# A change to a kernel

A Trainium2 kernel in Tile. Each change is traced through the code before it is run; then its result is given, and at the end why.

## The inputs

From the reference program:

~~~python
kernel_name = 'mk_prb_d1_jaxref_r4_bec8d0'
~~~

The reference program's inputs, by name, type and shape:

~~~text
L0_attn_x: float32 [4, 2048, 256]
L0_attn_Wq: float32 [256, 1024]
L0_attn_Wk: float32 [256, 1024]
L0_attn_Wv: float32 [256, 512]
L0_attn_Wo: float32 [512, 256]
L0_attn_Wg: float32 [256, 8]
L0_attn_bg: float32 [8]
L0_attn_Wog: float32 [256, 512]
L0_ffn_gate_w: float32 [64, 256]
L0_ffn_gate_bias: float32 [64]
L0_ffn_w_gate: float32 [64, 256, 128]
L0_ffn_w_up: float32 [64, 256, 128]
L0_ffn_w_down: float32 [64, 128, 256]
~~~

## The kernel

This version passes the check below. Parts that the changes do not touch are left out, as marked.

~~~python
from contextlib import ExitStack
import concourse.bass as bass
import concourse.tile as tile
from concourse import mybir
from concourse.masks import make_identity
from concourse._compat import with_exitstack
F32 = mybir.dt.float32
F32R = mybir.dt.float32r
F16 = mybir.dt.float16
BF16 = mybir.dt.bfloat16
I32 = mybir.dt.int32
AF = mybir.ActivationFunctionType
ALU = mybir.AluOpType
AX = mybir.AxisListType
PSUM = bass.MemoryType.PSUM
DRAM = bass.MemoryType.DRAM
P = 128
NT = 8192
NTL = NT // 128
D = 256
SEQ = 2048
H, DK, DV = 8, 128, 64
E, CAP, I = 64, 256, 128
G, TG, K = 8, 4, 8
SCALE = 2.5
GATE_NORM = 16.0
EPS = 1e-5
RT = 4
RB = RT * P
NB = NT // RB
S = 256
NS = NT // S
NCK = S // P
XW = D + E
ROWS = NT + P
UMIN = -40.0
# ... lines 37 to 51 stand in the diff
AHEAD = 2
EXPERTS = 4.7
def bc(ap, axis, n):
    a = ap.unsqueeze(axis)
    shape = list(a.shape)
    shape[axis] = n
    return a.to_broadcast(shape)
@with_exitstack
def gla_moe_kernel(ctx: ExitStack, tc: tile.TileContext, x, Wq, Wk, Wv, Wo, Wg, bg, Wog,
                   gate_wT, gate_bias, w_gate, w_up, w_down, out):
    nc = tc.nc
    xf = x.flatten_outer_dims()
    of = out.flatten_outer_dims()
    const = ctx.enter_context(tc.tile_pool(name="const", bufs=1))
    wts = ctx.enter_context(tc.tile_pool(name="wts", bufs=1))
    dram = ctx.enter_context(tc.tile_pool(name="dram", bufs=1, space=DRAM))
# ... lines 68 to 79 stand in the diff
    tmpc = setup.enter_context(tc.tile_pool(name="tmpc", bufs=1))
    ones = tmpc.tile([P, P], F32, name="ones")
    nc.vector.memset(ones, 1.0)
    u_le = const.tile([P, P], F32, name="u_le")
    nc.gpsimd.affine_select(out=u_le, in_=ones, pattern=[[1, P]], compare_op=ALU.is_ge,
                            fill=0.0, base=0, channel_multiplier=-1)
# ... lines 86 to 114 stand in the diff
    sq = const.tile([P, 6], F32, name="sq")
    nc.vector.memset(sq, 0.0)
    fit = const.tile([P, 6], F32, name="fit")
    unfit = const.tile([P, 6], F32, name="unfit")
    undo = const.tile([P, 1], F32, name="undo")
    def squares(j, t):
        n = t.shape[1] * t.shape[2]
        junk = stg1.tile([P, n], BF16, tag="junk", name="junk")
        nc.scalar.activation(junk, t.rearrange("p c n -> p (c n)"), AF.Square, accum_out=sq[:, j:j + 1])
    def fit_scales(js, tot):
        n = js.stop - js.start
        n2 = stg1.tile([P, n], F32, tag="n2", name="n2")
        nc.vector.tensor_reduce(n2, tot, axis=AX.X, op=ALU.add)
        y = stg1.tile([P, n], I32, tag="y", name="y")
        nc.vector.tensor_scalar(y, n2.bitcast(I32), 24, None, ALU.logical_shift_right)
        nc.vector.tensor_scalar(fit[:, js].bitcast(I32), y, -2.0 ** 23, 204 * 2.0 ** 23, ALU.mult, ALU.add)
        nc.vector.tensor_scalar(unfit[:, js].bitcast(I32), y, 2.0 ** 23, 40 * 2.0 ** 23, ALU.mult, ALU.add)
    def fit_small(j0, j1):
        js = slice(j0, j1)
        tot = ps["pj"].tile([P, j1 - j0], F32, tag="pj", name="tot")
        for k, u in enumerate((u_le, u_gt)):
# ... lines 136 to 138 left out
    def load_weight(name, j, w, n, pause=False):
        parts = []
        for i, c in enumerate(range(0, n, 512)):
            staged[0] += 1
            pool, tag = ((qk, "k"), (qk, "qt"), (ktp, "kt"))[staged[0] % 3]
            t = pool.tile([P, 2, 512], F32, tag=tag, name=f"{name}_f{i}")
            parts.append((slice(c, c + 512), t))
            def load(t=t, c=c):
                nc.sync.dma_start(out=t, in_=w.rearrange("(c p) n -> p c n", p=P)[:, :, c:c + 512])
            if not (pause and c):
                load()
        hl = tuple(wts.tile([P, 2, n], F16, name=f"{name}_{k}") for k in "hl")
        raw[name] = (j, parts) + hl
        return load
    def fit_weight(name):
# ... lines 154 to 160 stand in the diff
                                               stop=(i + c == len(parts))).ins
        fit_scales(slice(j, j + 1), tot)
    def split(hi, lo, t, scale):
        return (nc.scalar.activation(hi, t, AF.Copy, scale=scale).ins,
                nc.vector.scalar_tensor_tensor(lo, in0=t, scalar=scale, in1=hi,
                                               op0=ALU.mult, op1=ALU.subtract).ins)
    def split_weight(name, half=None):
        j, parts, hi, lo = raw[name]
        for i, (cs_, t) in enumerate(parts):
            if half in (None, i):
                made["hi " + name], made["lo " + name] = split(hi[:, :, cs_], lo[:, :, cs_], t, fit[:, j:j + 1])
        if half != 1:
            wparts[name] = (hi, lo)
    def split_wo(t):
        nc.vector.tensor_tensor(undo, unfit[:, WQ:WQ + 1], unfit[:, WK:WK + 1], ALU.mult)
        nc.vector.tensor_tensor(undo, undo, unfit[:, WV:WV + 1], ALU.mult)
        nc.vector.tensor_scalar(undo, undo, 0.5 / (QFIT * KFIT * VFIT), None, ALU.mult)
        hi = wts.tile([P, 4, D], F32R, name="wo_h")
        lo = wts.tile([P, 4, D], F32R, name="wo_l")
        split(hi, lo, t, undo)
        wparts["wo"] = (hi, lo)
        yield True
# ... lines 183 to 193 stand in the diff
    ps = {}
    def share_banks(n):
        if ps:
            ps.pop("stack").close()
        ps["stack"] = ctx.enter_context(ExitStack())
        ps["pj"] = ps["stack"].enter_context(tc.tile_pool(name=f"ps_pj{n}", bufs=n, space=PSUM))
        ps["mo"] = ps["stack"].enter_context(tc.tile_pool(name=f"ps_mo{n}", bufs=6 - n, space=PSUM))
    share_banks(4)
    def product(out_, a, b, first=True, last=True):
        nc.tensor.matmul(out_, lhsT=a[0], rhs=b[0], start=first, stop=False)
        nc.tensor.matmul(out_, lhsT=a[0], rhs=b[1], start=False, stop=False)
        return nc.tensor.matmul(out_, lhsT=a[1], rhs=b[0], start=False, stop=last).ins
    routing = ExitStack()
    r2 = routing.enter_context(tc.tile_pool(name="r2", bufs=2))
    r3 = routing.enter_context(tc.tile_pool(name="r3", bufs=3))
    dk = routing.enter_context(tc.tile_pool(name="dk", bufs=1))
    t5 = routing.enter_context(tc.tile_pool(name="t5", bufs=4))
# ... lines 211 to 216 stand in the diff
    sloti = r1.tile([P, 2], I32, name="sloti")
    nc.gpsimd.iota(sloti, pattern=[[P, 2]], base=0, channel_multiplier=1)
    nc.vector.tensor_copy(slot, sloti)
    srowi = r1.tile([P, CAP], I32, name="srowi")
    nc.gpsimd.iota(srowi, pattern=[[1, CAP]], base=0, channel_multiplier=0)
    nc.vector.tensor_copy(srow, srowi)
    nc.gpsimd.memset(cex, 0.0)
    for t in dd_t:
        nc.gpsimd.memset(t, 0.0)
        nc.gpsimd.memset(t[0:NTL, :, P:], float(P))
        nc.gpsimd.memset(t[0:1, :, P:], 0.0)
    zcnt = r1.tile([E, P], F16, name="zcnt")
    nc.vector.memset(zcnt, 0.0)
    lastc = r1.tile([E, NTL + 1], F16, name="lastc")
    nc.vector.memset(lastc[:, 0:1], 0.0)
    tri = r1.tile([P, G, G], F32, name="tri")
    nc.vector.memset(tri, 1.0)
    nc.gpsimd.affine_select(out=tri, in_=tri,
                            pattern=[[1, G], [-1, G]], compare_op=ALU.is_gt,
                            fill=0.0, base=0, channel_multiplier=0)
# ... lines 237 to 244 stand in the diff
        xt = r2.tile([P, RT, D], F32, name="xt")
        src = xf[rows, :].rearrange("(t p) d -> p t d", p=P)
        n = 2 if b == 0 else RT
        for t in range(0, RT, n):
            nc.sync.dma_start(out=xt[:, t:t + n], in_=src[:, t:t + n])
        batch[b] = {"xt": xt}
    def front(b):
        rows = slice(b * RB, (b + 1) * RB)
        xt = batch[b].pop("xt")
        st = r2.tile([P, RT, 6], F32, name="st")
        mv = r2.tile([P, RT, 2], F32, name="mv")
        for t in range(RT):
            nc.vector.bn_stats(out=st[:, t, :], in_=xt[:, t, :])
        for t in range(RT):
            nc.vector.bn_aggr(out=mv[:, t, :], in_=st[:, t, :])
        va = r2.tile([P, RT], F32, name="va")
        nc.vector.tensor_scalar(va, mv[:, :, 1], EPS, XFIT ** -2, ALU.add, ALU.mult)
        yi = r2.tile([P, RT], I32, name="yi")
        nc.vector.tensor_scalar(yi, va.bitcast(I32), 1, None, ALU.logical_shift_right)
        rstd = r2.tile([P, RT], F32, name="rstd")
        nc.vector.tensor_scalar(rstd.bitcast(I32), yi, -1.0, float(0x5f3759df), ALU.mult, ALU.add)
        yield True
        nt = r2.tile([P, RT], F32, name="nt")
        nb = r2.tile([P, RT], F32, name="nb")
        x16 = r1.tile([P, RT, 2, D], F16, name="x16")
        flat = x16.rearrange("p t a d -> p t (a d)")
        xT = r2.tile([P, RT, 2, 2, P], F16, name="xT")
        if b < 2:
            for _ in range(3):
                nc.vector.tensor_tensor(nt, rstd, rstd, ALU.mult)
                nc.vector.scalar_tensor_tensor(nt, in0=nt, scalar=-0.5, in1=va, op0=ALU.mult, op1=ALU.mult)
                nc.vector.scalar_tensor_tensor(rstd, in0=nt, scalar=1.5, in1=rstd, op0=ALU.add, op1=ALU.mult)
            nc.vector.scalar_tensor_tensor(nb, in0=mv[:, :, 0], scalar=-1.0, in1=rstd,
                                           op0=ALU.mult, op1=ALU.mult)
        else:
            for _ in range(3):
                nc.gpsimd.tensor_tensor(nt, rstd, rstd, ALU.mult)
                nc.gpsimd.tensor_tensor(nt, nt, va, ALU.mult)
                nc.gpsimd.tensor_scalar(nt, nt, -0.5, 1.5, ALU.mult, ALU.add)
                nc.gpsimd.tensor_tensor(rstd, rstd, nt, ALU.mult)
            nc.gpsimd.tensor_tensor(nb, mv[:, :, 0], rstd, ALU.mult)
            nc.gpsimd.tensor_scalar(nb, nb, -1.0, None, ALU.mult)
        if b < 2:
            for t in range(RT):
                made["hi"] = nc.scalar.activation(x16[:, t, 0, :], xt[:, t, :], AF.Identity,
                                                  bias=nb[:, t:t + 1], scale=rstd[:, t:t + 1]).ins
                xn = t5.tile([P, D], F32, tag="t5", name="xn")
                nc.vector.tensor_scalar(xn, xt[:, t, :], rstd[:, t:t + 1], nb[:, t:t + 1], ALU.mult, ALU.add)
                made["xn"] = nc.vector.tensor_tensor(x16[:, t, 1, :], xn, x16[:, t, 0, :], ALU.subtract).ins
        else:
            yield True
            for t in range(RT):
                nc.scalar.activation(xt[:, t, :], xt[:, t, :], AF.Identity,
                                     bias=nb[:, t:t + 1], scale=rstd[:, t:t + 1])
            yield True
            nc.scalar.copy(x16[:, :, 0, :], xt)
            nc.gpsimd.tensor_tensor(x16[:, :, 1, :], xt, x16[:, :, 0, :], ALU.subtract)
        n = 2 if b == 0 else RT
        for t in range(0, RT, n):
            made["xT"] = nc.sync.dma_start(
                out=xT[:, t:t + n].rearrange("p t a c i -> p (t a c) i"),
                in_=flat[:, t:t + n].rearrange("p t k -> p (t k)"), transpose=True).ins
        nc.sync.dma_start(out=xw_d[rows, 0:D].rearrange("(t p) d -> p t d", p=P),
                          in_=flat.bitcast(F32))
        yield True
        stored = nc.sync.dma_start(out=xT_d[b], in_=xT)
        with tc.issue_after(stored.ins):
            nc.sync.dma_start(out=of[rows, :], in_=xf[rows, :])
        batch[b]["xT"] = xT
        if 0 < b < NB - 1:
            load_x(b + 1)
        for _ in range(6 if b > 2 else 1):
            yield True
        lg = ps["mo"].tile([P, RT, E + H], F32, tag="mo", name="lg")
        for t in range(RT):
# ... lines 320 to 326 stand in the diff
        sc = r3.tile([P, RT, E], F32, name="sc")
        nc.scalar.activation(sc, lg[:, :, 0:E], AF.Sigmoid, scale=unfit[:, GATE:GATE + 1])
        batch[b]["sc"] = sc
        yield True
# ... lines 331 to 385 stand in the diff
        sfc = r1.tile([P, RT * G, G], F32, name="sfc")
        nc.gpsimd.tensor_tensor(sfc.rearrange("p (t g) k -> p t (g k)", t=RT), sc,
                                bc(gbias, 1, RT), ALU.add)
        h1 = r1.tile([P, RT * G, 4], F32, name="h1")
        l1 = r1.tile([P, RT * G, 4], F32, name="l1")
        nc.vector.tensor_tensor(h1, sfc[:, :, 0:4], sfc[:, :, 4:8], ALU.max)
        nc.vector.tensor_tensor(l1, sfc[:, :, 0:4], sfc[:, :, 4:8], ALU.min)
        hi, lo = h1, l1
        for n in (2, 1):
            h2 = r1.tile([P, RT * G, n], F32, name=f"h2_{n}")
            m2 = r1.tile([P, RT * G, n], F32, name=f"m2_{n}")
            l2 = r1.tile([P, RT * G, n], F32, name=f"l2_{n}")
# ... lines 398 to 402 left out
        gs = r1.tile([P, RT, G], F32, name="gs")
        nc.vector.tensor_tensor(gs.rearrange("p t g -> p (t g)"), hi[:, :, 0], lo[:, :, 0], ALU.add)
        yield True
        ga = bc(gs, 2, G)
        gb = bc(gs, 3, G)
# ... lines 408 to 411 left out
        nc.gpsimd.tensor_tensor(ce, ce, bc(tri, 1, RT), ALU.mult)
        nc.gpsimd.tensor_tensor(cg, cg, ce, ALU.add)
        rank = r1.tile([P, RT * G], F32, name="rank")
        nc.vector.tensor_reduce(rank, cg.rearrange("p t a b -> p (t a) b"), AX.X, ALU.add)
        gm = r1.tile([P, RT * G], F32, name="gm")
        nc.vector.tensor_scalar(gm, rank, TG - 0.5, None, ALU.is_lt)
        pen = r1.tile([P, RT * G], F32, name="pen")
        nc.vector.tensor_scalar(pen, gm, BIG, -BIG, ALU.mult, ALU.add)
        tmp = t5.tile([P, RT * G, G], F32, tag="t5", name="tmp")
        nc.gpsimd.tensor_tensor(tmp, sfc, bc(gm, 2, G), ALU.mult)
        nc.gpsimd.tensor_tensor(tmp, tmp, bc(pen, 2, G), ALU.add)
        yield True
        tmf = tmp.rearrange("p (t g) k -> p t (g k)", t=RT)
        m8 = r1.tile([P, RT, 8], F32, name="m8")
        rep = t5.tile([P, RT, E], F32, tag="t5", name="rep")
# ... lines 427 to 431 left out
        sel = r2.tile([P, RT, E], BF16, name="sel")
        nc.vector.tensor_tensor(sel, tmf, rep, ALU.not_equal)
        yield True
        cp = ps["mo"].tile([E, RT, P], F32, tag="mo", name="cp")
# ... lines 436 to 439 left out
        seen = r2.tile([E, 1], F32, name="seen")
        cr = r2.tile([E, RT, P], F16, name="cr")
# ... lines 442 to 444 left out
        else:
            nc.vector.tensor_scalar(seen, cp[:, RT - 1, P - 1:P], batch["seen"], None, ALU.add)
            nc.vector.tensor_scalar(cr, cp, batch["seen"], FULL, ALU.add, ALU.min)
        batch["seen"] = seen
        nc.gpsimd.tensor_copy(lastc[:, 1 + b * RT:1 + (b + 1) * RT], cr[:, :, P - 1])
        nc.sync.dma_start(
            out=cnt_d[(1 + b * RT) * E:(1 + (b + 1) * RT) * E, :].rearrange("(t e) i -> e t i", e=E), in_=cr)
        yield True
        ws = t5.tile([P, RT, E], F32, tag="t5", name="ws")
        nc.gpsimd.tensor_tensor(ws, sc, sel, ALU.mult)
        wsum = r1.tile([P, RT], F32, name="wsum")
        nc.vector.tensor_reduce(wsum, ws, AX.X, ALU.add)
        nc.vector.tensor_scalar(wsum, wsum, 1e-20, XFIT ** 2 / (SCALE * 0.5), ALU.add, ALU.mult)
        wr = r1.tile([P, RT], F32, name="wr")
        nc.vector.reciprocal(wr, wsum)
        nc.gpsimd.tensor_tensor(ws, ws, bc(wr, 2, E), ALU.mult)
        nc.sync.dma_start(out=xw_d[rows, D:XW].rearrange("(t p) e -> p t e", p=P), in_=ws)
        yield True
        del batch[b]
        yield True
    def lists():
        lct = ps["mo"].tile([NTL, E], F16, tag="mo", name="lct")
        nc.tensor.transpose(lct, lastc[:, 0:NTL], identh[0:E, 0:E])
        nc.vector.tensor_copy(cex[0:NTL], lct)
        yield True
    moe = {}
    def in_turn(issue):
        with tc.issue_after(moe["turn"]) if "turn" in moe else ExitStack():
            moe["turn"] = issue().ins
        return moe["turn"]
    def steps(g):
        both = []
        for t in range(2):
            c = moe["m1"].tile([NTL, NF, P], F16, name=f"c{t}")
            nc.sync.dma_start(out=c, in_=cnt_d[t * E:(t + NTL) * E, :].rearrange(
                "(t e) i -> t e i", e=E)[:, g * NF:(g + 1) * NF, :])
            both.append(c)
        nc.vector.tensor_tensor(dd_t[g % 2][0:NTL, :, 0:P], both[1], both[0], ALU.subtract)
    def find(e):
        m2 = moe["m2"]
        before = m2.tile([P, CAP], F16, name="before")
        nc.vector.tensor_scalar(before, srow, cex[:, e:e + 1], None, ALU.is_ge)
        row = ps["mo"].tile([P, 2, P + 1], F32, tag="mo", name="row")
# ... lines 488 to 492 left out
        for f in range(2):
            nc.vector.tensor_scalar(le_[:, f], row[:, f, 0:P], slot[:, f:f + 1], None, ALU.is_le, ALU.add,
                                    accum_out=place[:, f:f + 1])
        nc.vector.tensor_tensor(idx[:, e], row[:, :, P], place, ALU.add)
    def look(e):
        if e < E:
# ... lines 499 to 501 left out
    def fetch(e):
        xe = moe["w4"].tile([P, 2, XW], F32, name="xe", bufs=5)
# ... lines 504 to 507 left out
        return dict(xe=xe)
    def expert_weights(e, m):
        w = moe["w4"].tile([P, 6, I], F32, name="w", bufs=3)
# ... lines 511 to 514 left out
    def expert_in(e, m):
        xt = ps["mo"].tile([P, 2, 2, 2, P], F16, tag="mo", name="xet")
# ... lines 517 to 522 left out
        w3, m1 = moe["w3"], moe["m1"]
# ... lines 524 to 530 left out
        m.update(wh=wh, wl=wl, xh=xh, xl=xl)
        moe["late"].append((nc.vector, wl, m["w"], wh))
    def expert_mid(e, m):
        wh, wl, xh, xl = m["wh"], m["wl"], m["xh"], m["xl"]
        gu = ps["mo"].tile([P, 2, CAP], F32, tag="mo", name="gu")
# ... lines 536 to 539 left out
        hs = moe["m1"].tile([P, CAP], F32, name="hs")
        nc.scalar.activation(hs, gu[:, 0, :], AF.Tanh, scale=0.5 / XFIT)
        nc.vector.scalar_tensor_tensor(hs, in0=hs, scalar=1.0, in1=gu[:, 0, :],
                                       op0=ALU.add, op1=ALU.mult)
        nc.vector.tensor_tensor(hs, hs, gu[:, 1, :], ALU.mult)
        m["hs"] = hs
    def expert_split(e, m):
        hh = moe["m2"].tile([P, CAP], F32R, name="hh")
        hl = moe["m2"].tile([P, CAP], F32R, name="hl")
        nc.scalar.copy(hh, m["hs"])
        moe["late"].append((nc.vector, hl, m["hs"], hh))
        m["h"] = (hh, hl)
    def expert_out(e, m):
        wh, wl = (m[k][:, 4:6].rearrange("p c i -> p (c i)") for k in ("wh", "wl"))
        hh, hl = m["h"]
        yp = ps["mo"].tile([P, 2, D], F32, tag="mo", name="yp")
        for f in range(2):
            fs = slice(f * P, (f + 1) * P)
            product(yp[:, f, :], (hh[:, fs], hl[:, fs]), (wh, wl))
        y = moe["m2"].tile([P, 2, D], F32, name="y", bufs=4)
        for f in range(2):
            nc.scalar.activation(y[:, f, :], yp[:, f, :], AF.Copy, scale=m["xe"][:, f, D + e:D + e + 1])
        m["y"] = y
    adds = []
    def behind_adds(ins):
        for a in adds[-2:]:
            tc.add_manual_dep(ins, a.name, mybir.DependencyInfo(
                mybir.DependencyClass.Sync, mybir.DependencyReason.DATA), reason="adds")
    def expert_add(e, m):
        two = [in_turn(lambda: nc.gpsimd.indirect_dma_start(
            out=of, out_offset=bass.IndirectOffsetOnAxis(ap=idx[:, e, f:f + 1], axis=0),
            in_=m["y"][:, f, :], in_offset=None, compute_op=ALU.add,
            bounds_check=NT - 1, oob_is_err=False)) for f in range(2)]
        for ins in two:
            behind_adds(ins)
# ... lines 575 to 577 left out
    def expert_late():
        for eng, lo, full, hi in moe["late"]:
            eng.tensor_tensor(lo, full, hi, ALU.subtract)
        moe["late"] = []
    def expert_step(new):
        q = list(moe["at"])
        if new and moe["next"] < E:
            e = moe["next"]
            moe["at"].append([e, fetch(e), 0])
            moe["next"] += 1
            look(e + AHEAD + 1)
        mids = []
        for it in q:
# ... lines 591 to 594 left out
            if st == 2:
                mids.append((e, m))
# ... lines 597 to 599 left out
        moe["at"] = [it for it in moe["at"] if it[2] < len(expert_stages)]
# ... lines 601 to 604 left out
    def step():
        now = clock[0]
        clock[0] += 1
        with ExitStack() as es:
            if len(anchor) > 1:
                es.enter_context(tc.issue_after(anchor[-2]))
            for it in list(side):
                if it[0] <= now and next(it[1], None) is None:
                    side.remove(it)
        if "at" in moe:
            owed[0] += EXPERTS / STEPS
            new = owed[0] >= 1.0
            if new:
                owed[0] -= 1.0
            expert_late()
            if new or moe["next"] >= E:
# ... lines 621 to 627 stand in the diff
        if s == 0:
            xs = batch[0]["xT"][:, 0:NCK]
        else:
# ... lines 631 to 658 stand in the diff
        pj = ps["pj"].tile([P, NCK, 2, P], F32, tag="pj", name="pj")
        for i in range(2):
            cs_ = slice(col0 + i * n, col0 + (i + 1) * n)
            for c in range(2):
                made["pj"] = product(pj[:, :, i, :], (wh[:, c, cs_], wl[:, c, cs_]), (xh[:, :, c, :], xl[:, :, c, :]),
                                     c == 0, c == 1)
        return pj.rearrange("p c h t -> p c (h t)")
    def two_heads(t, i):
        return t[:, :, 2 * i:2 * i + 2, :].rearrange("p c h t -> p c (h t)")
    def gate(s, i):
        if i == 0:
            blk[s]["og"] = ogp.tile([P, NCK, 4, P], F32, name="og")
        pj = project(s, "wog", i * 2 * P, P)
        nc.scalar.activation(two_heads(blk[s]["og"], i), pj, AF.Tanh, scale=og_fit)
    def values(s, ck):
        B = blk[s]
        b, c0 = s // 2, (s % 2) * NCK
        xh, xl = B["x"]
        vp = ps["pj"].tile([P, H, DV], F32, tag="pj", name="pj")
        for c in range(2):
            product(vp.rearrange("p h v -> p (h v)"), (xh[:, ck, c, :], xl[:, ck, c, :]),
                    (wparts["wv"][0][:, c, :], wparts["wv"][1][:, c, :]), c == 0, c == 1)
        v = vp_.tile([P, H, DV], F32, name="v")
        nc.scalar.activation(v, vp, AF.Copy, scale=VFIT)
        B["v"][ck] = v
        if (s * NCK + ck + 1) % (SEQ // P):
# ... lines 685 to 691 stand in the diff
    def queries(s, half, i):
        B = blk[s]
        if i == 0:
# ... lines 695 to 710 stand in the diff
            B["k"][half] = qk.tile([P, NCK, 2, 4, P], F16, name="k")
        k = B["k"][half]
        pj = project(s, "wk", (half * 4 + 2 * i) * DK, DK)
        split(two_heads(k[:, :, 0], i), two_heads(k[:, :, 1], i), pj, DK ** -0.5 * KFIT)
        if i == 1:
            kt = ktp.tile([P, NCK * 2 * 4, P], F16, name="kt")
            made["kt"] = nc.sync.dma_start(out=kt, in_=k.rearrange("p c a h t -> p (c a h t)"), transpose=True).ins
            B["kt"][half] = kt
    def unit_a(s, half, ck):
        B = blk[s]
# ... lines 721 to 738 stand in the diff
            sp = ps_at.tile([P, 4, P], F32, name="sp", bufs=1)
        for i in range(4):
            product(sp[:, i, :], (k[:, ck, 0, i, :], k[:, ck, 1, i, :]), (qh[:, ck, i, :], ql[:, ck, i, :]))
        B["dc", half, ck], B["sp"] = dc, sp
    def unit_m(s, half, ck):
        B = blk[s]
        dc = B["dc", half, ck]
        anchor.append(nc.vector.tensor_tensor(dc, B["sp"], dc, ALU.mult).ins)
    state = [None, None]
    def unit_d(s, half, ck):
        B = blk[s]
        ch = s * NCK + ck
        first = ch % (SEQ // P) == 0
        last = (ch + 1) % (SEQ // P) == 0
        h0 = half * 4
        v, dc, qt = B["v"][ck], B["dc", half, ck], B["q"][half][2]
        od = ps_at.tile([P, 2, 2 * P], F32, name="od", bufs=1)
        op = od[:, 0].rearrange("p (j i) -> p j i", j=2)
        dp = od[:, 1].rearrange("p (h v) -> p h v", h=4)
        for j in range(2):
            for i in range(2):
                nc.tensor.matmul(op[i * DV:(i + 1) * DV, j, :], lhsT=v[:, h0 + 2 * j + i, :],
                                 rhs=dc[:, 2 * j + i, :], start=True, stop=first)
            if not first:
                for i in range(2):
                    nc.tensor.matmul(op[i * DV:(i + 1) * DV, j, :], lhsT=state[half][:, 2 * j + i, :],
                                     rhs=qt[:, ck, 2 * j + i, :], start=False, stop=True)
        if not last:
            kt, vw = B["kt"][half][:, ck * 8:ck * 8 + 8], B["vw"][ck]
            for i in range(4):
                product(dp[:, i, :], (kt[:, i, :], kt[:, 4 + i, :]),
                        tuple(t[:, h0 + i, :] for t in vw))
        if half == 0:
            B["oT"][ck] = vp_.tile([P, 4, P], F32, name="oT")
        nc.vector.scalar_tensor_tensor(
            B["oT"][ck][:, half * 2:half * 2 + 2, :], in0=B["og"][:, ck, half * 2:half * 2 + 2, :],
            scalar=1.0, in1=op, op0=ALU.add, op1=ALU.mult)
        if last:
            return
        new = w2.tile([P, 4, DV], F32, tag=f"state{half}", name=f"state{half}")
# ... lines 779 to 785 stand in the diff
        B = blk[s]
        oh_ = w2.tile([P, 4, P], F32R, name="oh")
        ol_ = w2.tile([P, 4, P], F32R, name="ol")
        nc.scalar.copy(oh_, B["oT"][ck])
        B["aux"].tensor_tensor(ol_, B["oT"][ck], oh_, ALU.subtract)
        B["oT"][ck] = (oh_, ol_)
    def output(s, ck):
        B = blk[s]
        if ck == 0:
            B["res"] = w2.tile([P, NCK, D], F32, name="res")
        oh_, ol_ = B["oT"][ck]
        rp = ps["pj"].tile([P, D], F32, tag="pj", name="pj")
# ... lines 798 to 800 left out
        nc.scalar.copy(B["res"][:, ck, :], rp)
    def finish(s):
        res = blk[s]["res"]
        rows = slice(s * S, (s + 1) * S)
        if s < NS - 1:
            behind_adds(nc.gpsimd.dma_start(out=of[rows, :].rearrange("(t p) d -> p t d", p=P), in_=res,
                                            accum_op=ALU.add).ins)
        else:
            mo = xsp.tile([P, NCK, D], F32, tag="xs", name="mo")
            dst = of[rows, :].rearrange("(t p) d -> p t d", p=P)
            with tc.issue_after(made["kt"]):
                behind_adds(nc.sync.dma_start(out=mo, in_=dst).ins)
            for t in range(NCK):
                nc.vector.tensor_tensor(mo[:, t], mo[:, t], res[:, t], ALU.add)
                behind_adds(nc.sync.dma_start(out=dst[:, t], in_=mo[:, t]).ins)
        del blk[s]
# ... lines 817 to 824 stand in the diff
        else:
            keys(s, 1, 0)
        unit_m(s, 0, 0)
        step()
        if n:
            keys(s, 1, 0)
        else:
            keys(s, 1, 1)
        step()
# ... lines 834 to 837 left out
        step()
        if s:
            finish(s - 1)
        unit_a(s, 0, 1)
        queries(s, 1, 1 if n else 0)
        unit_m(s, 0, 1)
        step()
        if n:
            keys(s, 1, 1)
# ... lines 847 to 853 stand in the diff
        step()
        if not n:
            unit_a(s, 1, 0)
            unit_m(s, 1, 0)
            unit_a(s, 1, 1)
            unit_d(s, 1, 0)
            split_o(s, 0)
            unit_m(s, 1, 1)
            output(s, 0)
# ... lines 863 to 885 left out
        split_o(s, 1)
        step()
    load_x(0)
    gw = stg.tile([P, 2, E], F32, name="gate_f")
    nc.sync.dma_start(out=gw, in_=gate_wT.rearrange("(c p) e -> p c e", p=P))
    wg = stg.tile([P, 2, H], F32, name="wg_f")
    nc.sync.dma_start(out=wg, in_=Wg.rearrange("(c p) h -> p c h", p=P))
    nc.sync.dma_start(out=brow, in_=bg.partition_broadcast(P))
    load_weight("wog", WOG, Wog, H * DV)
# ... lines 895 to 902 stand in the diff
    nc.vector.tensor_scalar(brow, brow, 1.0 / GATE_NORM, None, ALU.mult)
    squares(WOG, raw["wog"][1][0][1])
    f0 = front(0)
    for _ in range(3):
        next(f0)
    zrow = stg1.tile([P, XW], F32, name="zrow")
    nc.vector.memset(zrow, 0.0)
    with tc.issue_after(made["xT"]):
        later()
        nc.sync.dma_start(out=xw_d[NT:ROWS, :], in_=zrow)
        nc.sync.dma_start(out=cnt_d[0:E, :], in_=zcnt)
        load_x(1)
    fit_small(WOG, WG + 1)
    with tc.issue_after(made["hi"]):
        for j, t, cs_ in ((GATE, gw, slice(0, E)), (WG, wg, slice(E, E + H))):
            split(gwz[:, 0, :, cs_], gwz[:, 1, :, cs_], t, fit[:, j:j + 1])
        split_weight("wog")
    og_fit = const.tile([P, 1], F32, name="og_fit")
    nc.vector.tensor_scalar(og_fit, unfit[:, WOG:WOG + 1], 0.5, None, ALU.mult)
# ... lines 922 to 927 left out
    begin_block(0)
    after = tc.issue_after
    with after(made["lg"]):
        fit_weight("wq")
    with after(made["tot"]), after(made["ln"]):
        split_weight("wq", 0)
        gate(0, 0)
        gate(0, 1)
    with after(made["pj"]), after(made["hi wq"]):
        next(d0)
        next(d0)
        fit_weight("wk")
    with after(made["cs"]), after(made["exp"]):
# ... lines 941 to 956 stand in the diff
    with after(made["lo wk"]), after(made["hi wk"]):
        split_weight("wq", 1)
        split_weight("wk", 1)
    values(0, 1)
    wo_f = ogp.tile([P, 4, D], F32, tag="og", name="wo_f")
    with after(blk[0]["loaded"].ins):
        nc.sync.dma_start(out=wo_f, in_=Wo.rearrange("(c p) n -> p c n", p=P))
    side.append((2, split_wo(wo_f)))
    def start_front(b):
        return 0 if b < 2 else 6 if b == 2 else (b - 2) * STEPS
    for b in range(NB):
        if b:
            f = front(b)
            side.append((start_front(b), f))
            if b == 1:
                next(f)
        side.append((b * STEPS + (6 if b else 0), back(b)))
        for i, (b0, nb_) in enumerate(DGROUPS):
            if i and b0 + nb_ - 1 == b:
                side.append((start_front(b) + (11 if b > 2 else 6), decays(i)))
    for s in range(NS):
        if not side and "at" not in moe:
# ... lines 979 to 982 left out
            moe["w4"] = ctx.enter_context(tc.tile_pool(name="w4", bufs=2))
            moe["w3"] = ctx.enter_context(tc.tile_pool(name="w3", bufs=3))
            moe["m2"] = ctx.enter_context(tc.tile_pool(name="m2", bufs=2))
            moe["m1"] = ctx.enter_context(tc.tile_pool(name="m1", bufs=1))
            moe["next"], moe["at"], moe["late"] = 0, [], []
# ... lines 988 to 995 left out
def kernel(**inputs):
# ... lines 997 to 1003 left out
    for name in _INS:
# ... lines 1005 to 1009 left out
        args.append(nc.dram_tensor(f"in_{name}_dram", a.shape, _mybir.dt.from_np(a.dtype),
# ... lines 1011 to 1016 left out
~~~

## The check

Each version is built for the chip and then run in the instruction-level simulator with its race detector on. The run must end, and the outputs must be finite and agree with the reference within bounds. A version can fail by a data race, a semaphore race, a deadlock, NaN or inf, wrong values, a read of memory that it has not written, or a refusal by the build. The simulator fills memory that was never written with NaN and refuses most reads of bytes that still belong to an earlier tile. Tile gives a tile its slot at its first write; tiles of one tag take their slots in the order in which the code first writes them, while other ready work may be reordered; a deadlock over slots is found when the kernel is built. The race detector takes semaphore waits and drains, with what follows from them, as order. Queue order serves between TensorE's matmuls and transposes, except in the row-tile case below; on another engine it does not order a compute instruction's write after an earlier compute instruction's read, whatever the distance. It also counts as data races, when nothing orders them, two engines on one PSUM bank and 32-partition quadrant, reads included; two matmuls from different row tiles of one tiling mode into one bank and quadrant; and two Pool instructions in which different Q7 cores both read or both write the same 16 partitions, the cores being counted from each operand's start partition. A wait on an engine's compute instruction covers its earlier compute instructions. Most reads of SBUF or PSUM bytes last written under another tensor's name are refused, padding included.

## Change 1, to the kernel above

~~~diff
--- before.py
+++ after.py
@@ -37,15 +37,14 @@
 SMIN = 4.248354255291589e-18
 LMIN = -104.0
 BIG = 1e30
-CGRID = 1.5 * 2.0 ** 14
 XFIT = 2.0 ** 10
 QFIT = 2.0 ** -14
 KFIT = 2.0 ** -11
 VFIT = 2.0 ** -14
 FULL = 1024.0
-NPART = 3
-NJ = NPART * H
-KL = 2 * NJ + 2 * NPART
+NONE = -3e4
+GQ = 4
+Q = P // GQ
 DGROUPS = ((0, 1), (1, 1), (2, 2), (4, 4), (8, 4), (12, 4))
 STEPS = 12
 NF = 4
@@ -68,12 +67,9 @@
     xw_d = dram.tile([ROWS, XW], F32, name="xw_d")
     cnt_d = dram.tile([(NTL + 1) * E, P], F16, name="cnt_d")
     xT_d = [dram.tile([P, RT, 2, 2, P], F16, name=f"xT_d{b}") for b in range(NB)]
-    el_d = [dram.tile([n * H * RT, P], F32, name=f"el_d{b}") for b, n in DGROUPS]
-    lt_d = [dram.tile([2 * NPART, H, RT, P], BF16, name=f"lt_d{b}") for b in range(NB)]
+    la_d = [dram.tile([GQ, n * RT * H, P], F32, name=f"la_d{b}") for b, n in DGROUPS]
     ident = const.tile([P, P], F32, name="ident")
     make_identity(nc, ident)
-    identb = const.tile([P, P], BF16, name="identb")
-    nc.vector.tensor_copy(identb, ident)
     identh = const.tile([P, P], F16, name="identh")
     nc.vector.tensor_copy(identh, ident)
     setup = ExitStack()
@@ -86,29 +82,23 @@
     u_gt = const.tile([P, P], F32, name="u_gt")
     nc.gpsimd.affine_select(out=u_gt, in_=ones, pattern=[[-1, P]], compare_op=ALU.is_gt,
                             fill=0.0, base=0, channel_multiplier=1)
-    w_end = const.tile([P, NB, H, RT], F32, name="w_end")
+    NZ = NB * RT * H
+    wc = const.tile([P, 2, NZ], F32, name="wc")
+    ln = const.tile([P, 2, NZ], F32, name="ln")
     idx = const.tile([P, E, 2], I32, name="idx")
     cex = const.tile([P, E], F32, name="cex")
     slot = const.tile([P, 2], F32, name="slot")
     srow = const.tile([P, CAP], F16, name="srow")
     dd_t = [const.tile([P, NF, P + 2], F16, name=f"dd{i}") for i in range(2)]
-    mz = tmpc.tile([P, H], BF16, name="mz")
-    nc.vector.memset(mz, 0.0)
-    for q0 in (0, NJ + 2 * NPART):
-        for m in range(NPART):
-            nc.gpsimd.affine_select(out=mz, in_=mz, pattern=[[-1, H]],
-                                    compare_op=ALU.not_equal, fill=-1.0, base=-(q0 + 8 * m),
-                                    channel_multiplier=1)
-    NM = 4
-    mv_t = [const.tile([P, H, P], BF16, name=f"mv{i}") for i in range(NM)]
-    aj_t = [const.tile([P, NCK, P], BF16, name=f"aj{i}") for i in range(2)]
-    nc.gpsimd.tensor_copy(mv_t[0], bc(mz, 2, P))
-    for t in aj_t:
-        nc.vector.memset(t, 1.0)
+    later_ = const.tile([P, P], F32, name="later")
+    nc.vector.tensor_scalar(later_, u_le, -2.0 * NONE, NONE, ALU.mult, ALU.add)
     setup.close()
     onesb = const.tile([P, P], BF16, name="onesb")
     nc.vector.memset(onesb, 1.0)
     wparts = {}
+    by_head = dict(b=NB, t=RT)
+    w_end, wall_ = (wc[:, k].rearrange("p (b t h) -> p b t h", **by_head) for k in range(2))
+    lq, nl = (ln[:, k].rearrange("p (b t h) -> p b t h", **by_head) for k in range(2))
     raw = {}
     made = {}
     WQ, WK, WV, WOG, GATE, WG = range(6)
@@ -154,7 +144,7 @@
         j, parts = raw[name][:2]
         tot = ps["pj"].tile([P, 512], F32, tag="pj", name="tot")
         for i, (_, t) in enumerate(parts):
-            s2 = elp.tile([P, 2, 512], BF16, tag="el", name="s2")
+            s2 = elp.tile([P, 2, 512], BF16, tag="la", name="s2")
             (nc.vector if name == "wk" and i else nc.gpsimd).tensor_tensor(s2, t, t, ALU.mult)
             for c in range(2):
                 made["tot"] = nc.tensor.matmul(tot, lhsT=onesb, rhs=s2[:, c], start=(i + c == 0),
@@ -183,11 +173,9 @@
     xsp = ctx.enter_context(tc.tile_pool(name="xsp", bufs=2))
     qk = ctx.enter_context(tc.tile_pool(name="qk", bufs=2))
     ktp = ctx.enter_context(tc.tile_pool(name="ktp", bufs=2))
-    elp = ctx.enter_context(tc.tile_pool(name="elp", bufs=3))
+    elp = ctx.enter_context(tc.tile_pool(name="elp", bufs=4))
     ogp = ctx.enter_context(tc.tile_pool(name="ogp", bufs=2))
-    dcp = ctx.enter_context(tc.tile_pool(name="dcp", bufs=2))
     vp_ = ctx.enter_context(tc.tile_pool(name="vp", bufs=3))
-    smp = ctx.enter_context(tc.tile_pool(name="smp", bufs=4))
     w2 = ctx.enter_context(tc.tile_pool(name="w2", bufs=2))
     w1 = ctx.enter_context(tc.tile_pool(name="w1", bufs=1))
     ps_at = ctx.enter_context(tc.tile_pool(name="ps_at", bufs=1, space=PSUM))
@@ -211,6 +199,14 @@
     r1 = routing.enter_context(tc.tile_pool(name="r1", bufs=1))
     stg = routing.enter_context(tc.tile_pool(name="stg", bufs=1))
     stg1 = routing.enter_context(tc.tile_pool(name="stg1", bufs=1))
+    tq = r1.tile([P, GQ, P], F32, name="tq")
+    for g in range(GQ):
+        nc.vector.tensor_scalar(tq[:, g], u_le, u_le[:, g * Q:g * Q + 1], None, ALU.subtract)
+    uq = r1.tile([P, 4, P], F32, name="uq")
+    nc.vector.tensor_copy(uq[:, 0], u_gt)
+    nc.vector.memset(uq[:, 1], 1.0)
+    nc.vector.tensor_copy(uq[:, 2].rearrange("p (g i) -> p g i", g=GQ), bc(u_le[:, 0:P:Q], 2, Q))
+    nc.vector.tensor_tensor(uq[:, 3], uq[:, 2], u_le, ALU.subtract)
     lad = r1.tile([P, RT, P], BF16, name="lad")
     nc.vector.memset(lad, 1.0)
     nc.vector.tensor_copy(lad[:, 0], u_le)
@@ -237,8 +233,8 @@
     gwz = r1.tile([P, 2, 2, E + H], F16, name="gwz")
     gbias = r1.tile([P, E], F32, name="gbias")
     brow = r1.tile([P, H], F32, name="brow")
-    zs = r1.tile([P, NB, H, RT], F32, name="zs")
-    sg = r1.tile([P, NB, H, RT], F32, name="sg")
+    zs = r1.tile([P, NB, RT, H], F32, name="zs")
+    sg = r1.tile([P, NB, RT, H], F32, name="sg")
     batch = {}
     def load_x(b):
         rows = slice(b * RB, (b + 1) * RB)
@@ -320,7 +316,7 @@
             for c in range(2):
                 made["lg"] = product(lg[:, t, :], (xT[:, t, 0, c, :], xT[:, t, 1, c, :]),
                                      (gwz[:, 0, c, :], gwz[:, 1, c, :]), c == 0, c == 1)
-        nc.vector.scalar_tensor_tensor(zs[:, b].rearrange("p h t -> p t h"), in0=lg[:, :, E:E + H],
+        nc.vector.scalar_tensor_tensor(zs[:, b], in0=lg[:, :, E:E + H],
                                        scalar=unfit[:, WG:WG + 1], in1=bc(brow, 1, RT),
                                        op0=ALU.mult, op1=ALU.add)
         nc.scalar.activation(sg[:, b], zs[:, b], AF.Sigmoid)
@@ -331,55 +327,29 @@
     def decays(gi):
         b0, nb_ = DGROUPS[gi]
         n = nb_ * H * RT
-        z = zs[:, b0:b0 + nb_].rearrange("p b h t -> p (b h t)")
-        sm = sg[:, b0:b0 + nb_].rearrange("p b h t -> p (b h t)")
+        z = zs[:, b0:b0 + nb_].rearrange("p b t h -> p (b t h)")
+        sm = sg[:, b0:b0 + nb_].rearrange("p b t h -> p (b t h)")
         nc.vector.tensor_scalar(sm, sm, SMIN, None, ALU.max)
         made["ln"] = nc.scalar.activation(sm, sm, AF.Ln).ins
         nc.vector.tensor_scalar(z, z, -UMIN, 0.0, ALU.add, ALU.min)
         nc.vector.tensor_scalar(z, z, LMIN - UMIN, None, ALU.max)
         yield True
         nc.vector.tensor_tensor(z, z, sm, ALU.add)
-        g = dk.tile([P, 2, n], F32, tag="g", name="g")
-        nc.vector.tensor_scalar(g[:, 0, :], z, CGRID, CGRID, ALU.add, ALU.subtract)
-        made["g"] = nc.vector.tensor_tensor(g[:, 1, :], z, g[:, 0, :], ALU.subtract).ins
         yield True
         cs = ps["mo"].tile([P, 4, n], F32, tag="mo", name="cs")
-        nc.tensor.matmul(cs[:, 0:2, :].rearrange("p a n -> p (a n)"), lhsT=u_le,
-                         rhs=g.rearrange("p a n -> p (a n)"), start=True, stop=True)
-        for q in range(2):
-            nc.tensor.matmul(cs[:, 3, :], lhsT=u_le, rhs=g[:, q, :], start=(q == 0), stop=(q == 1))
-        made["cs"] = nc.tensor.matmul(cs[:, 2, :], lhsT=u_gt, rhs=z, start=True, stop=True).ins
-        le = dk.tile([P, n], F32, tag="le", name="le")
-        made["le"] = nc.scalar.activation(le.rearrange("p (b t h) -> p b h t", b=nb_, t=RT),
-                                          cs[:, 3, :].rearrange("p (b h t) -> p b h t", b=nb_, t=RT), AF.Exp).ins
-        made["exp"] = nc.scalar.activation(w_end[:, b0:b0 + nb_].rearrange("p b h t -> p (b h t)"),
-                                           cs[:, 2, :], AF.Exp).ins
-        lt = dk.tile([P, 2, nb_, NPART, H * RT], BF16, tag="lt", name="lt")
-        rs = dk.tile([P, 2, n], F32, tag="g", name="rs")
-        by_batch = dict(b=nb_)
-        c4 = cs[:, 0:2, :].rearrange("p a (b n) -> p a b n", **by_batch)
-        r4 = rs.rearrange("p a (b n) -> p a b n", **by_batch)
-        nc.vector.tensor_copy(lt[:, :, :, 0, :], c4)
-        nc.vector.tensor_tensor(r4, c4, lt[:, :, :, 0, :], ALU.subtract)
-        nc.vector.tensor_copy(lt[:, :, :, 1, :], r4)
-        nc.vector.tensor_tensor(r4, r4, lt[:, :, :, 1, :], ALU.subtract)
-        made["lt2"] = nc.vector.tensor_copy(lt[:, :, :, 2, :], r4).ins
-        yield True
-        ep = ps["mo"].tile([n, P], F32, tag="mo", name="ep")
-        nc.tensor.transpose(ep, le, ident)
-        els = dk.tile([n, P], F32, tag="ls", name="els")
-        nc.vector.tensor_copy(els, ep)
-        nc.sync.dma_start(out=el_d[gi], in_=els)
-        NR = NPART * H * RT
-        for i in range(nb_):
-            b = b0 + i
-            lp = ps["mo"].tile([NR, 2, P], BF16, tag="mo", name="ltp")
-            for q in range(2):
-                made["ltp"] = nc.tensor.transpose(lp[:, q, :], lt[:, q, i].rearrange("p a n -> p (a n)"), identb).ins
-            lts = r2.tile([NR, 2, P], BF16, name="lts")
-            made["lts"] = nc.vector.tensor_copy(lts, lp).ins
-            made["lt"] = nc.sync.dma_start(out=lt_d[b].rearrange("(q a) h c i -> (a h c) q i", q=2), in_=lts).ins
-            yield True
+        for k in range(4):
+            made["cs"] = nc.tensor.matmul(cs[:, k, :], lhsT=uq[:, k], rhs=z, start=True, stop=True).ins
+        cols = slice(b0 * RT * H, b0 * RT * H + n)
+        made["exp"] = nc.scalar.activation(wc[:, :, cols], cs[:, 0:2], AF.Exp).ins
+        nc.vector.tensor_copy(ln[:, :, cols], cs[:, 2:4])
+        yield True
+        ep = ps["mo"].tile([n, GQ, P], F32, tag="mo", name="ep")
+        made["ep"] = nc.tensor.matmul(ep.rearrange("n g i -> n (g i)"), lhsT=z,
+                                      rhs=tq.rearrange("p g i -> p (g i)"), start=True, stop=True).ins
+        las = dk.tile([n, GQ, P], F32, tag="las", name="las")
+        made["las"] = nc.vector.tensor_copy(las, ep).ins
+        nc.sync.dma_start(out=la_d[gi].rearrange("g n i -> n g i"), in_=las)
+        yield True
     def back(b):
         rows = slice(b * RB, (b + 1) * RB)
         sc = batch[b]["sc"]
@@ -621,7 +591,7 @@
                 expert_step(new)
     blk = {}
     def begin_block(s):
-        blk[s] = dict(el=[None, None], wall=[None, None], q=[None, None], k=[None, None], kt=[None, None],
+        blk[s] = dict(la=[None, None], q=[None, None], k=[None, None], kt=[None, None],
                       v=[None] * NCK, vw=[None] * NCK, oT=[None] * NCK)
         blk[s]["aux"] = nc.gpsimd if s < NB else nc.vector
         b, c0 = s // 2, (s % 2) * NCK
@@ -631,28 +601,16 @@
             xs = xsp.tile([P, NCK, 2, 2, P], F16, name="xs")
             nc.sync.dma_start(out=xs, in_=xT_d[b][:, c0:c0 + NCK])
         blk[s]["x"] = xs[:, :, 0], xs[:, :, 1]
-    def load_block(s):
-        if s:
-            begin_block(s)
+    def load_la(s, half):
         b, c0 = s // 2, (s % 2) * NCK
-        aj = aj_t[s % 2]
-        lt = lt_d[b].rearrange("a h c i -> (a h) c i")
-        nc.sync.dma_start(out=aj[0:NJ], in_=lt[0:NJ, c0:c0 + NCK, :])
-        nc.sync.dma_start(out=aj[NJ + 2 * NPART:KL], in_=lt[NJ:2 * NJ, c0:c0 + NCK, :])
-        mv = []
-        for ck in range(NCK):
-            t = mv_t[(s * NCK + ck) % NM]
-            loaded = nc.sync.dma_start(out=t[NJ:NJ + 2 * NPART], in_=lt_d[b][:, :, c0 + ck, :])
-            mv.append(t)
-        blk[s].update(loaded=loaded, aj=aj, mv=mv)
-    def load_el(s, half):
-        b, c0 = s // 2, (s % 2) * NCK
-        el = elp.tile([P, NCK, 4, P], F32, name="el")
+        la = elp.tile([P, NCK, 4, P], F32, tag="la", name="la")
         gi = max(i for i, g in enumerate(DGROUPS) if g[0] <= b)
         r0 = ((b - DGROUPS[gi][0]) * RT + c0) * H
-        src = el_d[gi][r0:r0 + NCK * H, :].rearrange("(c h) i -> c (h i)", h=H)[:, half * 4 * P:(half + 1) * 4 * P]
-        nc.sync.dma_start(out=el.rearrange("p c h t -> p c (h t)"), in_=src.partition_broadcast(P))
-        blk[s]["el"][half] = el
+        src = la_d[gi][:, r0:r0 + NCK * H, :].rearrange("g (c h) i -> g c (h i)", h=H)[:, :, half * 4 * P:(half + 1) * 4 * P]
+        for g in range(GQ):
+            blk[s]["loaded"] = nc.sync.dma_start(out=la[g * Q:(g + 1) * Q].rearrange("p c h t -> p c (h t)"),
+                                                 in_=src[g].partition_broadcast(Q))
+        blk[s]["la"][half] = la
     def project(s, name, col0, n):
         wh, wl = wparts[name]
         xh, xl = blk[s]["x"]
@@ -685,7 +643,7 @@
             vwh = vp_.tile([P, H, DV], F16, name="vwh")
             vwl = vp_.tile([P, H, DV], F16, name="vwl")
             vw = w1.tile([P, H, DV], F32, name="vw")
-            B["aux"].tensor_tensor(vw, v, bc(w_end[:, b, :, c0 + ck], 2, DV), ALU.mult)
+            B["aux"].tensor_tensor(vw, v, bc(w_end[:, b, c0 + ck, :], 2, DV), ALU.mult)
             nc.scalar.copy(vwh, vw)
             B["aux"].tensor_tensor(vwl, vw, vwh, ALU.subtract)
             B["vw"][ck] = (vwh, vwl)
@@ -695,16 +653,24 @@
             B["q"][half] = tuple(qk.tile([P, NCK, 4, P], dt, name=n)
                                  for n, dt in (("qh", F16), ("ql", F16), ("qt", F32)))
         qh, ql, qt = (two_heads(t, i) for t in B["q"][half])
-        el = B["el"][half]
+        b, c0 = s // 2, (s % 2) * NCK
+        el = elp.tile([P, NCK, 2, P], F32, tag="el", name="el", bufs=2)
+        for ck in range(NCK):
+            for h in range(2):
+                hh = half * 4 + 2 * i + h
+                nc.scalar.activation(el[:, ck, h], B["la"][half][:, ck, 2 * i + h], AF.Exp,
+                                     bias=lq[:, b, c0 + ck, hh:hh + 1])
         pj = project(s, "wq", (half * 4 + 2 * i) * DK, DK)
         split(qh, ql, pj, QFIT)
-        read = nc.vector.scalar_tensor_tensor(qt, in0=pj, scalar=QFIT, in1=two_heads(el, i),
+        nc.vector.scalar_tensor_tensor(qt, in0=pj, scalar=QFIT, in1=el.rearrange("p c h t -> p c (h t)"),
                                        op0=ALU.mult, op1=ALU.mult)
         if i == 1:
-            wall = smp.tile([P, NCK, 4], F32, name="wall")
-            with tc.issue_after(read.ins):
-                B["aux"].tensor_copy(wall, el[:, :, :, P - 1])
-            B["wall"][half] = wall
+            la = B["la"][half]
+            if "at" in moe:
+                nc.vector.tensor_tensor(la, la, bc(bc(later_, 1, 4), 1, NCK), ALU.min)
+            else:
+                nc.gpsimd.affine_select(out=la, in_=la, pattern=[[0, NCK], [0, 4], [1, P]], compare_op=ALU.is_ge,
+                                        fill=NONE, base=0, channel_multiplier=-1)
     def keys(s, half, i):
         B = blk[s]
         if i == 0:
@@ -721,18 +687,10 @@
         qh, ql, _ = B["q"][half]
         k = B["k"][half]
         h0 = half * 4
-        lp = ps["pj"].tile([P, 4, P], F32, tag="pj", name="lp")
-        nc.tensor.matmul(lp.rearrange("p h i -> p (h i)"), lhsT=B["aj"][:, ck, :],
-                         rhs=B["mv"][ck][:, h0:h0 + 4, :].rearrange("p h i -> p (h i)"),
-                         start=True, stop=True)
-        dc = dcp.tile([P, 4, P], F32, name="dc")
-        nc.scalar.activation(dc, lp, AF.Relu, scale=-1.0)
-        nc.scalar.activation(dc, dc, AF.Exp, scale=-1.0)
-        if "at" in moe:
-            nc.vector.tensor_tensor(dc, dc, bc(u_le, 1, 4), ALU.mult)
-        else:
-            nc.gpsimd.affine_select(out=dc, in_=dc, pattern=[[0, 4], [1, P]], compare_op=ALU.is_ge,
-                                    fill=0.0, base=0, channel_multiplier=-1)
+        b, c = s // 2, (s % 2) * NCK + ck
+        dc = B["la"][half][:, ck]
+        for i in range(4):
+            nc.scalar.activation(dc[:, i], dc[:, i], AF.Exp, bias=nl[:, b, c, h0 + i:h0 + i + 1])
         if (s, half, ck) == (NS - 1, 1, 1):
             sp = ps["mo"].tile([P, 4, P], F32, tag="mo", name="sp")
         else:
@@ -779,7 +737,8 @@
         if first:
             nc.vector.tensor_copy(new, dp)
         else:
-            B["aux"].tensor_tensor(new, state[half], bc(B["wall"][half][:, ck, :], 2, DV), ALU.mult)
+            B["aux"].tensor_tensor(new, state[half], bc(wall_[:, s // 2, (s % 2) * NCK + ck, h0:h0 + 4], 2, DV),
+                                   ALU.mult)
             nc.vector.tensor_tensor(new, new, dp, ALU.add)
         state[half] = new
     def split_o(s, ck):
@@ -817,8 +776,8 @@
     def block(s):
         n = s + 1 < NS
         if n:
-            load_block(s + 1)
-            load_el(s + 1, 0)
+            begin_block(s + 1)
+            load_la(s + 1, 0)
         unit_a(s, 0, 0)
         if n:
             queries(s, 1, 0)
@@ -847,7 +806,7 @@
         else:
             queries(s, 1, 1)
         if n:
-            load_el(s + 1, 1)
+            load_la(s + 1, 1)
             gate(s + 1, 0)
         step()
         unit_d(s, 0, 1)
@@ -895,8 +854,6 @@
     load_weight("wv", WV, Wv, H * DV)
     load_weight("wq", WQ, Wq, H * DK)
     later = load_weight("wk", WK, Wk, H * DK, True)
-    for t in mv_t[1:]:
-        nc.sync.dma_start(out=t, in_=mv_t[0])
     squares(GATE, gw)
     nc.vector.tensor_scalar(wg, wg, 1.0 / GATE_NORM, None, ALU.mult)
     squares(WG, wg)
@@ -941,16 +898,15 @@
         values(0, 0)
     for _ in d0:
         pass
-    load_block(0)
+    load_la(0, 0)
+    load_la(0, 1)
     with after(blk[0]["loaded"].ins):
-        load_el(0, 0)
-        load_el(0, 1)
         nc.sync.dma_start(out=gbias, in_=gate_bias.partition_broadcast(P))
     with after(made["cs"]), after(made["exp"]):
         queries(0, 0, 0)
-    with after(made["exp"]), after(made["lts"]):
+    with after(made["exp"]), after(made["las"]):
         split_weight("wk", 0)
-    with after(made["ltp"]):
+    with after(made["ep"]):
         queries(0, 0, 1)
         keys(0, 0, 0)
         keys(0, 0, 1)
~~~

### Trace

1. The hunks, in order.
- Constants: `NONE = -3e4`, `GQ = 4`, `Q = 32`.
- DRAM: `la_d[gi]` `[4, n*32, 128]` replaces `el_d`, `lt_d`; `identb` goes.
- `const`: `wc`, `ln` `[P, 2, 512]` and `later_` come; `w_end`, `mz`, `mv_t`, `aj_t` go.
- `w_end`, `wall_`, `lq`, `nl` are views in `(b t h)` order.
- `s2` moves to tag `la`.
- `elp` gets 4 bufs; `dcp`, `smp` go.
- `r1` gains `tq`, `uq`.
- `zs`, `sg` and the write of `zs` turn to `[NB, RT, H]`.
- `decays`: four matmuls into `cs`, one into `ep` (tag `mo`), `las` stored to `la_d`.
- `load_la`: four DMAs of 32 partitions, tag `la`.
- `values`: new `w_end` index.
- `queries`: `el` (tag `el`, 2 bufs) from Exp; `la` masked in place at `i == 1`.
- `unit_a`: `dc` is a slice of `la`.
- `unit_d`: reads `wall_`.
- `block` and prologue: new calls, keys `las` and `ep`.

2. The tables. The pattern `[[1, P]]` with multiplier -1 and `is_ge` gives `u_le[p, i] = 1` for p ≤ i. Write C[i] for the sum of `z` over tokens 0..i of a chunk. `tq[p, g, i] = u_le[p, i] - u_le[p, 32g]`, so `ep[r, g, i] = C[i] - C[32g]`. `uq[:, 2]` repeats columns 0, 32, 64, 96 of `u_le` 32 times each, so `cs[j, 2] = C[32g(j)]`. `uq[:, 3]` gives `cs[j, 3] = C[32g(j)] - C[j]`. `uq[:, 1]` is ones, so `cs[j, 1] = C[127]` on every partition, the value that the old `el[:, :, :, P - 1]` exponentiated. `uq[:, 0]` is `u_gt`, the old source of `w_end`. All four planes of `uq` and of `tq` are written before `decays`.

3. Do the sums come out as before? Partition j of group g holds `la = C[i] - C[32g]`. In `queries`, the bias `lq` gives exp(C[i]); at j = 100, g = 3, i = 5: (C[5] - C[96]) + C[96] = C[5], at most about 0, so no overflow. In `unit_a`, the bias `nl` gives exp(C[i] - C[j]). For i < j the mask applies: `later_ = u_le * 6e4 - 3e4` is +3e4 where j ≤ i and -3e4 elsewhere. The `min` keeps unmasked entries, which are at most 0. `nl` is at most about 31 × 104 = 3224, so the masked argument stays below -26000 and Exp gives 0. The `affine_select` branch keeps i - p ≥ 0 and fills `NONE`, the same mask.

4. Rounding. The old code split C into parts; the new one adds two fp32 terms. The cancelling part in `unit_a` spans at most 31 tokens. In `queries` it spans up to 96 tokens; with `z` near -0.7 that is a magnitude near 67, where an fp32 step is 7.6e-6. The Trainium skill, "ScalarE: Activation LUTs", reports exp off by up to 165 ULP, about 2e-5 relative. The new error is of that size or below.

5. Indices. Groups give n = 32, 32, 64, 128, 128, 128, with `cols` 0:32, 32:64, 64:128, 128:256, 256:384, 384:512, which cover all of `wc` and `ln`. Rows of `la_d` follow `(b t h)`. For s = 0, `r0 = 0`, rows 0:16 of 32. For s = 11, b = 5, c0 = 2, gi = 3, `r0 = (4 + 2) * 8 = 48`. For s = 31, b = 15, gi = 5, `r0 = (12 + 2) * 8 = 112`, rows 112:128, in bounds. `w_end[:, b, c0 + ck, :]` is `[P, 8]` and the `wall_` slice `[P, 4]`; both match their broadcasts.

6. PSUM. At n = 128, `cs` is 4 × 128 fp32 and `ep` is 512 fp32 on 128 partitions: one bank each, moving size 512, which the Trainium skill, "TensorE: Matmul & The Clock Gate", allows for every dtype. Each `cs` matmul has `start=True, stop=True`; a later start clears bits, not data, and nothing accumulates. Do the ScalarE Exp of `cs[:, 0:2]` and the VectorE copy of `cs[:, 2:4]` collide? They are one tile, and Tile serializes two engines on one bank of a tensor. No Pool operand is in PSUM.

7. Are the producers traced before the readers? `decays` keeps its first three yields. The third advance writes `wc`, `ln`, `made["cs"]` and `made["exp"]`, where the old one wrote `w_end`. The fourth writes `la_d`, where the old one wrote `el_d`. `load_la` stands where `load_el` stood. In the prologue `for _ in d0` finishes the group, so `made["las"]`, `made["ep"]` and `la_d[0]` exist before use, and `load_la(0, *)` sets `loaded`. The first `next(d0)` is in lines 922 to 927, which are left out.

8. In-place order on `la`. The mask must follow both Exp reads and precede `unit_a`. It is the last act of `queries(..., 1)`. For half 1 with `n` true, `queries(s, 1, 0)` then `queries(s, 1, 1)` come early in the block. For s = 31, `queries(s, 1, 0)`, the `else: queries(s, 1, 1)` and `unit_a(s, 1, 0)` follow in that order. For s = 0 the prologue runs both half-0 calls before `block(0)`. The half-0 calls of later blocks are in left-out lines; `unit_a(s, 0, 0)` opens the block and reads `B["q"][0]`. All accesses are to one tile, on which Tile tracks reads and writes, so DMA, ScalarE, Pool, VectorE and TensorE are chained by semaphores.

9. Can tag `la` deadlock? A tile now lives until `unit_d` reads `dc`. At `load_la(s + 1, 0)` the live tiles are (s,0), (s,1), (s+1,0); (s-1,1) ended, since `split_o(s - 1, 1)` closes the earlier block on a finished `oT`. At `load_la(s + 1, 1)`, before `unit_d(s, 0, 1)`, four are live: (s,0), (s,1), (s+1,0), (s+1,1). `bufs=4` holds exactly that. The `s2` tiles are consumed by their own matmuls. Each `el` is freed by the `qt` write of the same call, so 2 slots suffice.

10. Operands. The `min` has inputs `[P, 2, 4, P]`, both from partition 0. The biases are fp32 `[P, 1]` slices in SBUF. The four DMAs cover partitions 0:32 to 96:128 with contiguous runs of 512 elements, so every byte of `la` is written. `affine_select` now has three pattern entries, one per free dimension; the Trainium skill does not say how many it accepts.

11. Space per partition. Long-lived, removed: 256 + 2048 + 8192 + 1024 + 4096 + 128 + 12288 = 28032 B. Added: 4096 + 4096 + 512 + 16384 + 4096 = 29184 B, or +1152 B. Routing pools: 4608 B removed, 6144 B added, +1536 B. The total cannot be formed, since several tiles are left out.

12. Forecast. No fault follows from the printed lines. The open risks are a build refusal from 2.6 KiB of growth or the three-entry pattern, then the rounding of step 4. The riskiest new access is the long-lived in-place `la`, closed by `tc.tile_pool(name="elp", bufs=4)` and by the mask at the end of `queries`. The version should pass.

Verdict before the run: it passes the check (chance of passing: 68 in 100).

### Result

The version passed the check. It also gave the right result on a Trainium2 chip.

## Why change 1 passed

A near version produced NaN or inf:

~~~text
NonfiniteError: dt.float32@la_462_set:[[1024, 128], [1, 128]]_acted has 34 nonfinite elements, 0.20751953125%
~~~

From that version to this one:

~~~diff
--- before.py
+++ after.py
@@ -43,4 +43,5 @@
 VFIT = 2.0 ** -14
 FULL = 1024.0
+NONE = -3e4
 GQ = 4
 Q = P // GQ
@@ -90,4 +91,6 @@
     srow = const.tile([P, CAP], F16, name="srow")
     dd_t = [const.tile([P, NF, P + 2], F16, name=f"dd{i}") for i in range(2)]
+    later_ = const.tile([P, P], F32, name="later")
+    nc.vector.tensor_scalar(later_, u_le, -2.0 * NONE, NONE, ALU.mult, ALU.add)
     setup.close()
     onesb = const.tile([P, P], BF16, name="onesb")
@@ -171,9 +174,7 @@
     qk = ctx.enter_context(tc.tile_pool(name="qk", bufs=2))
     ktp = ctx.enter_context(tc.tile_pool(name="ktp", bufs=2))
-    elp = ctx.enter_context(tc.tile_pool(name="elp", bufs=3))
+    elp = ctx.enter_context(tc.tile_pool(name="elp", bufs=4))
     ogp = ctx.enter_context(tc.tile_pool(name="ogp", bufs=2))
-    dcp = ctx.enter_context(tc.tile_pool(name="dcp", bufs=2))
     vp_ = ctx.enter_context(tc.tile_pool(name="vp", bufs=3))
-    smp = ctx.enter_context(tc.tile_pool(name="smp", bufs=4))
     w2 = ctx.enter_context(tc.tile_pool(name="w2", bufs=2))
     w1 = ctx.enter_context(tc.tile_pool(name="w1", bufs=1))
@@ -664,4 +665,11 @@
         nc.vector.scalar_tensor_tensor(qt, in0=pj, scalar=QFIT, in1=el.rearrange("p c h t -> p c (h t)"),
                                        op0=ALU.mult, op1=ALU.mult)
+        if i == 1:
+            la = B["la"][half]
+            if "at" in moe:
+                nc.vector.tensor_tensor(la, la, bc(bc(later_, 1, 4), 1, NCK), ALU.min)
+            else:
+                nc.gpsimd.affine_select(out=la, in_=la, pattern=[[0, NCK], [0, 4], [1, P]], compare_op=ALU.is_ge,
+                                        fill=NONE, base=0, channel_multiplier=-1)
     def keys(s, half, i):
         B = blk[s]
@@ -681,12 +689,7 @@
         h0 = half * 4
         b, c = s // 2, (s % 2) * NCK + ck
-        dc = dcp.tile([P, 4, P], F32, name="dc")
+        dc = B["la"][half][:, ck]
         for i in range(4):
-            nc.scalar.activation(dc[:, i], B["la"][half][:, ck, i], AF.Exp, bias=nl[:, b, c, h0 + i:h0 + i + 1])
-        if "at" in moe:
-            nc.vector.scalar_tensor_tensor(dc, in0=dc, scalar=1.0, in1=bc(u_le, 1, 4), op0=ALU.min, op1=ALU.mult)
-        else:
-            nc.gpsimd.affine_select(out=dc, in_=dc, pattern=[[0, 4], [1, P]], compare_op=ALU.is_ge,
-                                    fill=0.0, base=0, channel_multiplier=-1)
+            nc.scalar.activation(dc[:, i], dc[:, i], AF.Exp, bias=nl[:, b, c, h0 + i:h0 + i + 1])
         if (s, half, ck) == (NS - 1, 1, 1):
             sp = ps["mo"].tile([P, 4, P], F32, tag="mo", name="sp")
~~~

The weak place is the Exp in `unit_a`. Partition j of `la` holds C[i] − C[32g], where C is the running sum of `z`. The bias `nl` adds C[32g] − C[j], so the argument is C[i] − C[j]. This is positive for i < j, and fp32 exp overflows near 88.7.

The earlier passing kernel clamped first, with `AF.Relu, scale=-1.0`. The change removes that clamp. The guard is now the `if i == 1:` block of `queries`, which masks `la` before the Exp, by `ALU.min` against `later_` or by `fill=NONE`. `nl` is at most 31 × 104 = 3224, so a masked argument is at most −30000 + 3224 = −26776.

The near version exponentiated the unmasked `B["la"][half][:, ck, i]` and masked `dc` afterwards. The message names `la_462_set` with pattern `[[1024, 128], [1, 128]]`. That is one 128 × 128 slice of `la`, and 34 of 16384 elements is the 0.2075% reported. The instruction is the Exp of `unit_a`: the Exp in `queries` reads the same shape, but its argument is C[i] ≤ 0, and it reads `la` before the mask in the passing version too.

The rule comes from the message: a non-finite activation result fails at once, whatever a later mask does. The near version's later `min` with 1.0 or `fill=0.0` would likely have removed the inf on a chip (not run).

The trace in hindsight. Step 1 lists `mz` under `const`, but it was a tile of `tmpc`, which `setup.close()` ends; nothing rests on it, and step 11 rightly does not count it. Step 3 decided it: it bounded the masked argument below −26000 (recounted −26776), and step 8 placed the mask before `unit_a`. The trace treated the mask as giving zeros and never sized what the argument reaches at i < j without the mask, which is what overflowed in the near version.

The result settles the doubts of step 12: the growth of 1152 + 1536 = 2688 B fits, the three-entry `pattern` builds, and the rounding stays within bounds, on the chip as well.

Step 7 (the first `next(d0)`) and step 8 (the half-0 `queries` calls of later blocks) rested on left-out lines. Step 4 rested on a guessed `z` near −0.7.

To carry over. When a change removes a clamp ahead of an Exp of cumulative-sum differences, bound the argument on the entries that are to be masked as well. Check that the mask is applied before the Exp and is large enough to outweigh the bias added afterwards.
